# A change to a kernel

A Trainium2 kernel in raw Bass. Each change is traced through the code before it is run; then its result is given, and at the end why.

## The inputs

From the reference program:

~~~python
kernel_name = 'mk_xattn_ffn_d1_seqx_r8_2c07eb'
~~~

The reference program's inputs, by name, type and shape:

~~~text
x: float32 [16, 56, 256]
ctx_512: float32 [16, 1500, 64]
L0_xattn_Wq: float32 [256, 256]
L0_xattn_Wkv_expand: float32 [512, 64]
L0_xattn_Wout: float32 [256, 256]
L0_ffn_w_gate: float32 [1024, 256]
L0_ffn_w_up: float32 [1024, 256]
L0_ffn_w_down: float32 [256, 1024]
~~~

## The kernel

This version passes the check below. Parts that the changes do not touch are left out, as marked.

~~~python
from contextlib import ExitStack
from concourse import mybir
F32, BF16, F16 = mybir.dt.float32, mybir.dt.bfloat16, mybir.dt.float16
ALU = mybir.AluOpType
ACT = mybir.ActivationFunctionType
AX_X = mybir.AxisListType.X
P = 128
EPS = 1e-5
NEG = -3.0e38
MAGIC = 1.5 * 2.0 ** 23
CODED = MAGIC + 0x4600
NT_SLOT0 = 8
GU0 = NT_SLOT0
# ... lines 14 to 42 stand in the diff
           ('gpsimd', 'gpsimd'), ('vector', 'vector')]
FINISHER = ['gpsimd', 'gpsimd', 'gpsimd', 'gpsimd', 'gpsimd', 'vector', 'vector']
def xattn_ffn(nc, x, ctx_512, wq, wkv, wout, w_gate, w_up, w_down, out):
    B, S, C = x.shape
    L = ctx_512.shape[2]
    I = w_gate.shape[0]
    HD = 16
    R = 3
    NB = 4
    NH = C // HD
    T = B * S
    NT = T // P
    HALVES = C // P
    NP = B // 2
    PJ = NP // 2
    Q = 64
    RH = Q // HD
    HV = HD + 1
    CT = 2 * 2 * S
    KT = PJ * 2 * S
# ... lines 63 to 67 left out
    WN = I * C
    WF = WN // P
    PIECE = 1024
    NPIECE = WF // PIECE
    SCALE = float(HD) ** -0.5
    assert T % P == 0 and S <= Q and HALVES == 2 and NG == 2 and KT <= 512 and NT == 7 and L == Q and NP == GU0
# ... lines 74 to 82 stand in the diff
    for t in range(NT):
# ... lines 84 to 96 stand in the diff
    with ExitStack() as ctx:
        def sb(name, shape, dt=F32):
            return ctx.enter_context(nc.sbuf_tensor(name, shape, dt))
        def sem(name):
            return ctx.enter_context(nc.semaphore(name))
        x_sb = sb("x_sb", [P, NT, C])
        ctx_sb = sb("ctx_sb", [2 * S, PJ, 2, L])
        wq_sb = sb("wq_sb", [P, HALVES, C])
        wkv_in_sb = sb("wkv_in_sb", [P, 4, L])
        wkv_sb = sb("wkv_sb", [P, 4, 2, L])
        wo_sb = sb("wo_sb", [P, HALVES, C])
        wf_sb = sb("wf_sb", [P, 3, WF])
        xn_sb = sb("xn_sb", [P, 4, C])
        xnT = sb("xnT", [P, HALVES, T])
        wqT = sb("wqT", [P, HALVES, C])
        woT = sb("woT", [P, HALVES, C])
        wkvT = sb("wkvT", [P, 2 * C])
        ctxT = sb("ctxT", [P, KT + Q - S])
        kT = sb("kT", [P, 2, HALVES, KT])
        k_wide = sb("k_wide", [P, 2, HALVES, RH, KT])
        qT = sb("qT", [P, HALVES, B, Q])
# ... lines 118 to 130 left out
        minus_half = sb("minus_half", [P, 2])
        minus_magic = sb("minus_magic", [P, 1])
        table_in, table_out = sb("table_in", [P, 1]), sb("table_out", [P, 1])
        mean_w = sb("mean_w", [P, P])
        stats = sb("stats", [P, 2 * NT, 6])
        mv = sb("mv", [P, 2 * NT, 2])
        veps = sb("veps", [P, 2 * NT])
        negm = sb("negm", [P, 2 * NT])
        rstd = sb("rstd", [P, 2 * NT])
# ... lines 140 to 159 left out
        MI = [ctx.enter_context(nc.psum_tensor(f"bank{i}", [P, 512], F32)) for i in range(NB)]
        x_in = [sem(f"x_in{i}") for i in range(len(X_PARTS))]
        ctx_in = sem("ctx_in")
        ctx2_in = sem("ctx2_in")
        wkv_in, wq_in, wo_in, wkv_ready = sem("wkv_in"), sem("wq_in"), sem("wo_in"), sem("wkv_ready")
        wf_in = [sem(f"wf_in{i}") for i in range(3)]
        wt_in = [sem(f"wt_in{i}") for i in range(3)]
        out_done = sem("out_done")
        const_ready = sem("const_ready")
        pads_ready = sem("pads_ready")
        max_ready, stats_ready = sem("max_ready"), sem("stats_ready")
        y_amax_ready, y_scale_ready = sem("y_amax_ready"), sem("y_scale_ready")
        h_amax_ready, h_scale_ready = sem("h_amax_ready"), sem("h_scale_ready")
# ... lines 173 to 178 stand in the diff
        scores_written, sub_ready = sem("scores_written"), sem("sub_ready")
        exp_ready, rden_ready = sem("exp_ready"), sem("rden_ready")
        veps_ready, negm_ready, rstd_ready = sem("veps_ready"), sem("negm_ready"), sem("rstd_ready")
        y_ready = sem("y_ready")
        yint_ready = sem("yint_ready")
        asum_ready = sem("asum_ready")
        w_inv_ready = sem("w_inv_ready")
        w_int_ready, tern_ready = sem("w_int_ready"), sem("tern_ready")
        gu_written, silu_ready, h_ready = sem("gu_written"), sem("silu_ready"), sem("h_ready")
        gu_scale_ready = sem("gu_scale_ready")
        table_in_ready = sem("table_in_ready")
        warm_ready = sem("warm_ready")
        o_ready = sem("o_ready")
        r_ready = sem("r_ready")
        hint_ready = {(e, c): sem(f"hint_{e}{c}") for e in ("gpsimd", "vector") for c in range(NG)}
# ... lines 194 to 196 left out
        def wait_read(eng, *jobs):
            for bank in range(NB):
                counts = [misc_no[j] // NB + 1 for j in jobs if misc_no[j] % NB == bank]
                if counts:
                    eng.wait_ge(misc_read[bank], max(counts))
        def misc_read_at(job):
            return misc_read[misc_no[job] % NB], misc_no[job] // NB + 1
# ... lines 204 to 207 left out
        CONSTS = ["ident", "minus_half", "head_mask", "sel", "causal", "ident_h"]
        def const(eng, name):
            eng.wait_ge(const_ready, CONSTS.index(name) + 1)
        def x_part(t):
            return next(i for i, (a, b) in enumerate(X_PARTS) if a <= t < b)
        def widen(eng, ops, slot, engine):
            for c, hf, g in WIDENINGS.get((slot, engine), []):
                j0, j1 = KEY_GROUPS[c][g]
# ... lines 216 to 222 stand in the diff
        x_v = x.rearrange("b s c -> (b s) c").rearrange("(t p) c -> p t c", p=P)
        out_v = out.rearrange("b s c -> (b s) c").rearrange("(t p) c -> p t c", p=P)
        def round_h(eng, ops, engine, t, c):
            if ROUNDER[t][c] != engine:
                return
            eng.wait_ge(r_ready, t + 1)
            if t >= 2:
                eng.wait_ge(misc_written, misc_no[("ht", t - 2)] + 1)
            ops.tensor_scalar(h_int[:, t % 2, c, :], h_sb[:, t % 3, GC * c:GC * c + GC], r_tok[:, 1, t:t + 1], CODED,
# ... lines 232 to 238 stand in the diff
            elif kind == "ctx":
                c, par = divmod(i, 2)
# ... lines 241 to 246 stand in the diff
                eng.dma_start(wq_sb[:, :, :], wq.rearrange("(o p) c -> p o c", p=P)).then_inc(wq_in, 16)
            elif kind == "wo":
                eng.dma_start(wo_sb[:, :, :], wout.rearrange("(o p) c -> p o c", p=P)).then_inc(wo_in, 16)
            else:
                w = (w_gate, w_up, w_down)[i]
                eng.dma_start(wf_sb[:, i, :].rearrange("p (a c) -> p a c", c=w.shape[1]),
                              w.rearrange("(a p) c -> p a c", p=P)).then_inc(wf_in[i], 16)
        def read_misc(eng, copy, job):
            n = misc_no[job]
            kind, i = job[0], job[1]
            bank = MI[n % NB]
            eng.wait_ge(misc_written, n + 1)
            if kind == "wkvT":
                last = copy(wkvT[:, :], bank[:, :])
# ... lines 261 to 275 stand in the diff
                    last = copy(v_wide[:, VB * i:VB * i + VB, :, HV * par:HV * par + HD],
                                bank[:, :].rearrange("p (b h d) -> p b h d", b=VB, d=HD),
                                scale=parity_mask[:, par:par + 1])
            elif kind == "mean":
                last = copy(w_scale[:, i:i + 1], bank[:, 0:1], bias=EPS)
            elif kind == "tr":
                if i >= 2:
                    eng.wait_ge(misc_written, misc_no[("pv", i - 2)] + 1)
                n0 = 4 * 2 * S * job[2]
                last = copy(pT[:, i % 2, n0:n0 + 4 * 2 * S].rearrange("p (m b q) -> p m b q", m=4, b=2),
                            bank[:, :].rearrange("p (m b q) -> p m b q", m=4, b=2)[:, :, :, 0:S])
            elif kind == "aT":
                last = copy(attnT[:, :, 2 * S * i:2 * S * i + 2 * S].rearrange("p i (b q) -> p i b q", b=2),
                            bank[:, 0:C].rearrange("p (i b q) -> p i b q", i=HALVES, b=2)[:, :, :, 0:S])
            elif kind == "xqT":
                codes = bank[:, :].bitcast(F16)[:, 0:C].rearrange("p (i o) -> p i o", i=HALVES)
                last = copy(xqT[:, i, :, :], codes, scale=256.0, bias=-1536.0)
            elif kind == "ht":
                if i >= 2:
                    eng.wait_ge(misc_written, misc_no[("dn", i - 2)] + 1)
                last = copy(hT[:, i % 2, :, :], bank[:, :].bitcast(F16).rearrange("p (c q) -> p c q", c=NC8),
                            scale=256.0, bias=-1536.0)
            last.then_inc(misc_read[n % NB], 1)
        def read_misc_jobs(eng, copy, engine, s):
            for job in misc[s]:
                if reader(job) == engine:
                    read_misc(eng, copy, job)
# ... lines 303 to 316 left out
        def _(pool):
# ... lines 318 to 322 left out
            own = sem("pool_chain")
# ... lines 324 to 336 left out
            done(nc.gpsimd.tensor_tensor(head_mask[:, 0:RH], head_mask[:, 0:RH], head_mask[:, RH:2 * RH], ALU.add))
# ... lines 338 to 341 left out
            link(nc.gpsimd.affine_select(out=causal[0:Q, :], in_=causal[0:Q, :], compare_op=ALU.is_ge, fill=NEG,
                                         base=0, pattern=[[-1, S]], channel_multiplier=1))
            done(nc.gpsimd.affine_select(out=causal[Q:, :], in_=causal[Q:, :], compare_op=ALU.is_ge, fill=NEG,
                                         base=0, pattern=[[-1, S]], channel_multiplier=1))
# ... lines 346 to 382 stand in the diff
                if s in OP_AT:
                    moments_to_factors(NT + OP_AT[s])
            def second_rstd(s):
                if s in OP_AT:
                    power(NT + OP_AT[s])
            def second_layer_norm(s):
                if s in OP_AT:
                    t = OP_AT[s]
# ... lines 391 to 393 left out
                    normalise(NT + t, t, y_sb[:, t % 2, :], yn_ready)
            def round_tokens(s):
                if s in AMAX_AT:
                    t = AMAX_AT[s]
                    pool.wait_ge(y_ready, t + 1)
                    if t >= 2:
                        pool.wait_ge(misc_written, misc_no[("xqT", t - 2)] + 1)
                    nc.gpsimd.tensor_scalar(y_int[:, t % 2, :], y_sb[:, t % 2, :], r_tok[:, 0, t:t + 1], CODED,
                                            ALU.mult, ALU.add).then_inc(yint_ready, 1)
            def round_weights(s):
                for i in range(3 * NPIECE):
                    if s == ROUND_SLOTS[i]:
# ... lines 406 to 408 left out
                        nc.gpsimd.tensor_scalar(piece, piece, w_inv[:, w:w + 1], MAGIC, ALU.mult,
                                                ALU.add).then_inc(w_int_ready, 1)
# ... lines 411 to 414 left out
            def add_residual(s):
                t = s - DN0
                if 0 <= t < NT and FINISHER[t] != "vector":
                    wait_read(pool, ("dn", t))
                    nc.gpsimd.tensor_tensor(o_sb[:, t, :], o_sb[:, t, :], x_sb[:, t, :],
                                            ALU.add).then_inc(o_ready, 1)
# ... lines 421 to 437 left out
        def _(act):
            def load_tables(function):
                nc.scalar.activation(table_out[:, :], table_in[:, :], function)
            for name in ACT_LOADS:
                if name == "tables":
                    act.wait_ge(table_in_ready, 1)
                    load_tables(ACT.Exp)
                else:
# ... lines 446 to 452 stand in the diff
                    act.wait_ge(sub_ready, u + 1)
                    nc.scalar.activation(probs[:, u % R, :, 0:S], probs[:, u % R, :, 0:S],
                                         ACT.Exp).then_inc(exp_ready, 1)
# ... lines 456 to 466 stand in the diff
                    read_misc(act, copy, ("tr", u, 0))
                    read_misc(act, copy, ("tr", u, 1))
            def sum_magnitudes(s):
                if s in ABS_SLOTS:
                    w = ABS_SLOTS.index(s)
# ... lines 472 to 474 left out
            def ternary_signs(s):
                for i in range(3 * NPIECE):
                    if s == SIGN_SLOTS[i]:
# ... lines 478 to 482 left out
            def silu_gate(s, c):
                t = s - GU0
                if 0 <= t < NT:
# ... lines 486 to 490 left out
                    nc.scalar.activation(g_sb[:, t % 2, GC * c:GC * c + GC], SC[:, j % 4, :], ACT.Silu,
                                         scale=s_out[:, 0, t:t + 1]).then_inc(silu_ready, 1)
            def read_gated(s):
                if 0 <= s - HT0 < NT:
                    read_misc(act, copy, ("ht", s - HT0))
            def scale_down_product(s):
                t = s - DN0
                if 0 <= t < NT and FINISHER[t] != "vector":
                    n = misc_no[("dn", t)]
                    act.wait_ge(misc_written, n + 1)
                    act.wait_ge(dn_scale_ready, t + 1)
# ... lines 502 to 519 stand in the diff
        @block.vector
        def _(dve):
            def copy(dst, src, scale=None, bias=None):
                if bias is not None:
                    return nc.vector.tensor_scalar(dst, src, 1.0, bias, ALU.mult, ALU.add)
                if scale is not None:
                    return nc.vector.tensor_scalar(dst, src, scale, 1.0, ALU.mult, ALU.mult)
                return nc.vector.tensor_copy(dst, src)
            nc.vector.memset(table_in[:, :], 0.0).then_inc(table_in_ready, 1)
            nc.vector.memset(warm[:, :], 0.0).then_inc(warm_ready, 1)
            for par in range(2):
                for half in range(2):
                    rows = slice(Q * half, Q * half + Q)
# ... lines 533 to 535 left out
            nc.vector.memset(qT[:, :, :, S:], 0.0)
            nc.vector.memset(ctxT[:, KT:], 0.0)
            nc.vector.memset(pT[:, :, NH // 2 * 2 * S:], 1.0)
            nc.vector.memset(probs[:, :, :, S:], 0.0).then_inc(pads_ready, 1)
            def ln1_moments(first, last):
                for t in range(first, last):
                    dve.wait_ge(x_in[x_part(t)], 16)
                    nc.vector.bn_stats(stats[:, t, :], x_sb[:, t, :]).then_inc(stats_ready, 1)
                for t in range(first, last):
                    dve.wait_ge(stats_ready, t + 1)
                    nc.vector.bn_aggr(mv[:, t, :], stats[:, t, :]).then_inc(mv_ready, 1)
# ... lines 547 to 563 stand in the diff
                u = s
                if u < NP:
                    dve.wait_ge(scores_written, u + 1)
                    nc.vector.tensor_reduce(mx[:, u % R, :].rearrange("p (r h) -> p r h", r=2), scores_of(u), axis=AX_X,
                                            op=ALU.max).then_inc(max_ready, 1)
            def subtract_maxima(s):
                u = s
                if u < NP:
                    dve.wait_ge(max_ready, u + 1)
                    if u >= R:
                        dve.wait_ge(misc_written, misc_no[("tr", u - R, 1)] + 1)
                    nc.vector.tensor_tensor(probs[:, u % R, :, 0:S].rearrange("p (r h) k -> p r h k", r=2),
                                            scores_of(u),
# ... lines 577 to 584 stand in the diff
                    dve.wait_ge(misc_written, n + 1)
                    nc.vector.reciprocal(rden[:, u % 2, :, None], sums[:, :, HD:HV]).then_inc(rden_ready, 1)
                    dve.wait_ge(rden_ready, u + 1)
                    if u >= 2:
                        dve.wait_ge(misc_written, misc_no[("aT", u - 2)] + 1)
                    nc.vector.tensor_tensor(attn[:, u % 2, :].rearrange("p (h d) -> p h d", h=NH), sums[:, :, 0:HD],
# ... lines 591 to 599 stand in the diff
                if s in OP_AT:
                    t = OP_AT[s]
                    n = misc_no[("op", t)]
                    dve.wait_ge(misc_written, n + 1)
                    nc.vector.tensor_tensor(x_sb[:, t, :], MI[n % NB][:, 0:C], x_sb[:, t, :],
                                            ALU.add).then_inc(misc_read[n % NB], 1)
            def second_stats(s):
                if s in OP_AT:
                    t = OP_AT[s]
                    wait_read(dve, ("op", t))
                    nc.vector.bn_stats(stats[:, NT + t, :], x_sb[:, t, :]).then_inc(stats_ready, 1)
            def second_moments(s):
                if s in OP_AT:
                    t = OP_AT[s]
                    dve.wait_ge(stats_ready, NT + t + 1)
                    nc.vector.bn_aggr(mv[:, NT + t, :], stats[:, NT + t, :]).then_inc(mv_ready, 1)
# ... lines 616 to 621 left out
            def token_scales(s):
                if s in AMAX_AT:
                    t = AMAX_AT[s]
                    dve.wait_ge(y_amax_ready, t + 1)
                    nc.vector.tensor_scalar(s_tok[:, 0, t:t + 1], amax[:, 0, t:t + 1], 1.0 / 127.0, EPS,
                                            ALU.mult, ALU.add).then_inc(y_scale_ready, 1)
# ... lines 628 to 632 left out
            def gate_up_scales(s):
                if s in AMAX_AT:
# ... lines 635 to 637 left out
                    nc.vector.tensor_tensor(s_out[:, 0:2, t], w_scale[:, 0:2], s_tok[:, 0, t:t + 1].to_broadcast([P, 2]),
                                            ALU.mult).then_inc(gu_scale_ready, 1)
# ... lines 640 to 644 left out
            def gate_times_up(s, c):
                t = s - GU0
                if 0 <= t < NT:
# ... lines 648 to 653 left out
                    nc.vector.scalar_tensor_tensor(h_sb[:, t % 3, cols], SC[:, j % 4, :], s_out[:, 1, t:t + 1],
                                                   g_sb[:, t % 2, cols], ALU.mult, ALU.mult).then_inc(h_ready, 1)
# ... lines 656 to 661 left out
            def gated_scales(s):
                t = s - GU0
                if 0 <= t < NT:
                    dve.wait_ge(h_amax_ready, t + 1)
                    nc.vector.tensor_scalar(s_tok[:, 1, t:t + 1], amax[:, 1, t:t + 1], 1.0 / 127.0, EPS,
                                            ALU.mult, ALU.add).then_inc(h_scale_ready, 1)
            def invert_gated_scales(s):
                t = s - GU0
                if 0 <= t < NT:
# ... lines 671 to 673 left out
                    nc.vector.tensor_tensor(s_out[:, 2, t:t + 1], s_tok[:, 1, t:t + 1], w_scale[:, 2:3],
                                            ALU.mult).then_inc(dn_scale_ready, 1)
# ... lines 676 to 679 left out
            def add_down_product(s):
                t = s - DN0
                if 0 <= t < NT:
                    if FINISHER[t] != "vector":
                        return
                    n = misc_no[("dn", t)]
                    dve.wait_ge(misc_written, n + 1)
                    dve.wait_ge(dn_scale_ready, t + 1)
# ... lines 688 to 694 stand in the diff
                read_misc_banks(s)
                first_moments(s)
                token_scales(s)
                invert_token_scales(s)
                add_attention(s)
                second_stats(s)
                gate_up_scales(s)
                second_moments(s)
# ... lines 703 to 709 stand in the diff
                second_stats(s)
                gate_up_scales(s)
# ... lines 712 to 717 stand in the diff
                gated_scales(s)
                invert_gated_scales(s)
                round_gated(s, 0)
# ... lines 721 to 723 left out
        def _(pe):
            def mm(*a, **k):
                return nc.tensor.matmul(*a, **k)
            def take_bank(job):
                n = misc_no[job]
# ... lines 729 to 731 left out
            def write_values(i):
                jobs = [("v", i), ("v", i + 2)]
                assert misc_no[jobs[1]] == misc_no[jobs[0]] + 1
                wait_read(pe, ("wkvT", 0), ("ctxT", 0))
                pe.wait_ge(pads_ready, 1)
                both = [take_bank(job) for job in jobs]
                wv = wkvT[:, C:2 * C].rearrange("l (h e d) -> l e h d", e=2, d=HD)
                for b in range(VB):
                    c0 = S * (VB * i + b)
                    for half in range(2):
                        rows = slice(Q * half, Q * half + Q)
                        for par in range(2):
                            last = mm(both[half][Q * par:Q * par + Q, P * b:P * b + P], ctxT[rows, c0:c0 + Q],
                                      wv[rows, par, :, :], start=True, stop=True)
                            if b == VB - 1 and par == 1:
                                last.then_inc(misc_written, 1)
            def write_misc(job):
                kind, i = job[0], job[1]
# ... lines 750 to 753 left out
                bank = take_bank(job)
                if kind == "wkvT":
                    const(pe, "ident")
                    pe.wait_ge(wkv_ready, 1)
                    for o in range(4):
                        last = nc.tensor.transpose(bank[:, P * o:P * o + P],
                                                   wkv_sb[:, o, :, :].rearrange("p e l -> p (e l)"), ident[:, :])
                elif kind == "ctxT":
                    pe.wait_ge(ctx_in, 32)
                    pe.wait_ge(ctx2_in, 32)
                    for j in range(PJ):
# ... lines 765 to 774 stand in the diff
                    for a in range(HALVES):
                        for o in range(HALVES):
# ... lines 777 to 793 stand in the diff
                    last = mm(bank[:, 0:1], mean_w[:, :], asum[:, i:i + 1], start=True, stop=True)
                elif kind == "xqT":
                    pe.wait_ge(yint_ready, i + 1)
                    const(pe, "ident_h")
                    codes = y_int[:, i % 2, :].bitcast(F16)
                    for a in range(HALVES):
                        last = nc.tensor.transpose(bank[:, :].bitcast(F16)[:, P * a:P * a + P],
                                                   codes[:, 2 * P * a:2 * P * a + 2 * P:2], ident_h[:, :])
                last.then_inc(misc_written, 1)
            def scores(s):
                u = s
                if u >= NP:
                    return
                c, j = divmod(u, PJ)
                b = 2 * (u % 2)
                if u >= 2:
                    pe.wait_ge(sub_ready, u - 1)
# ... lines 811 to 818 stand in the diff
                for r in range(2):
                    rows = slice(Q * r, Q * r + Q)
                    for par in range(2):
                        out_ = SC[Q * par:Q * par + Q, b + r, 0:2 * CT].rearrange("p (h k) -> p h k", k=S)
                        mm(out_, sel[rows, :], causal[rows, None, :].to_broadcast([Q, 2 * RH, S]), start=True, stop=False)
                for hf in range(HALVES):
                    for r in range(2):
                        rows = slice(Q * r, Q * r + Q)
                        for par in range(2):
                            c0 = S * (2 * j + par)
                            out_ = SC[Q * par:Q * par + Q, b + r, CT * hf:CT * hf + CT]
                            last = mm(out_.rearrange("p (h k) -> p h k", k=S), qT[rows, hf, 2 * u + par, :],
                                      k_wide[rows, c, hf, :, c0:c0 + S], start=False, stop=(hf == HALVES - 1))
                last.then_inc(scores_written, 1)
            def transpose_probabilities(s):
                u = s - 1
                if 0 <= u < NP:
                    pe.wait_ge(exp_ready, u + 1)
                    for r in range(2):
                        bank = take_bank(("tr", u, r))
# ... lines 839 to 843 left out
                        last.then_inc(misc_written, 1)
            def products_with_v(s):
                u = s - 1
                if 0 <= u < NP:
                    bank = take_bank(("pv", u))
                    wait_read(pe, ("tr", u, 0), ("tr", u, 1), ("v", u // 2))
                    for m in range(NH // 2):
                        r, hf, e = m // 4, m % 4 // 2, m % 2
                        jp = 4 * hf + 2 * r + e
                        for par in range(2):
                            c0 = 2 * S * m + S * par
# ... lines 855 to 862 stand in the diff
                    for a in range(HALVES):
                        last = nc.tensor.transpose(bank[:, P * a:P * a + P], attn[:, u % 2, P * a:P * a + P], ident[:, :])
                    last.then_inc(misc_written, 1)
            def gate_up(s, c):
                t = s - GU0
                if 0 <= t < NT:
                    for w in range(2):
                        j = 4 * t + 2 * c + w
                        if j == 0:
                            pe.wait_ge(sub_ready, NP)
# ... lines 873 to 893 left out
            def output_projection(s):
                if s in OP_AT:
                    t = OP_AT[s]
                    need = (P * (t + 1) - 1) // (2 * S)
                    bank = take_bank(("op", t))
                    wait_read(pe, ("woT", 0), *[("aT", u) for u in range(need + 1)])
# ... lines 900 to 902 left out
                    last.then_inc(misc_written, 1)
            def transpose_gated(s):
                t = s - HT0
                if 0 <= t < NT:
# ... lines 907 to 914 left out
                    last.then_inc(misc_written, 1)
            def down_projection(s):
                t = s - DN0
                if 0 <= t < NT:
                    bank = take_bank(("dn", t))
# ... lines 920 to 922 left out
                    for c in range(NC8):
                        last = mm(bank[:, 0:C], hT[:, t % 2, c, :], wdT[:, :, c, :],
                                  start=(c == 0), stop=(c == NC8 - 1))
# ... lines 926 to 943 stand in the diff
_INS = ["x", "ctx_512", "L0_xattn_Wq", "L0_xattn_Wkv_expand", "L0_xattn_Wout",
        "L0_ffn_w_gate", "L0_ffn_w_up", "L0_ffn_w_down"]
_OUTS = [((16, 56, 256), "float32")]
# ... lines 947 to 963 left out
~~~

## The check

Each version is built for the chip and then run in the instruction-level simulator with its race detector on. The run must end, and the outputs must be finite and agree with the reference within bounds. A version can fail by a data race, a semaphore race, a deadlock, NaN or inf, wrong values, a read of memory that it has not written, or a refusal by the build. The simulator fills memory that was never written with NaN and refuses most reads of bytes that still belong to an earlier tile.

## Change 1, to the kernel above

~~~diff
--- before.py
+++ after.py
@@ -14,29 +14,33 @@
 HT0 = GU0 + 2
 DN0 = HT0 + 1
 OP_SLOTS = [3, 4, 5, 6, 7, 8, 9]
-AMAX_SLOTS = [4, 5, 6, 7, 8, 9, 10]
-XQ_SLOTS = [5, 6, 7, 8, 9, 10, 11]
-LN1_SLOTS = [0, 0, 1]
-ABS_SLOTS = [0, 1, 2]
-MEAN_SLOTS = [1, 2, 3]
-ROUND_SLOTS = [2, 2, 3, 4, 4, 5]
-SIGN_SLOTS = [3, 3, 4, 5, 5, 6]
+AMAX_SLOTS = [4, 5, 6, 7, 8, 10, 11]
+XQ_SLOTS = [5, 6, 7, 8, 10, 12, 13]
+LN1_SLOTS = {-1: [2], 0: [3], 1: [4], 2: [5], 3: [6]}
+ABS_SLOTS = [1, 2, 3]
+MEAN_SLOTS = [2, 3, 4]
+ROUND_SLOTS = [3, 3, 4, 4, 5, 5]
+SIGN_SLOTS = [4, 4, 5, 5, 6, 6]
 WARM_PRODUCTS = 9
 WARM_MORE = {('wkvT', 0): 3, ('ctxT', 0): 2}
 X_PARTS = [(0, 2), (2, 4), (4, 7)]
 SYNC_LOADS = ['x0', 'ctx0', 'ctx1', 'x1', 'x2', 'f0', 'wo0', 'f1', 'f2']
-ACT_LOADS = ['wkv0', 'wq0', 'ctx2', 'ctx3', 'tables']
-MISC_JOBS = {-1: [('wkvT', 0), ('ctxT', 0), ('wqT', 0), ('k', 0, 0), ('k', 0, 1), ('xT', 0), ('xT', 1), ('q', 0)],
-             0: [('v', 0), ('v', 2), ('xT', 2), ('xT', 3), ('q', 1)],
-             1: [('k', 1, 0), ('k', 1, 1), ('xT', 4), ('xT', 5), ('woT', 0)],
-             2: [('v', 1), ('v', 3), ('q', 2)],
-             3: [('xT', 6)],
-             4: [('q', 3)]}
-VECTOR_READS = [('ctxT', 0), ('xT', 1), ('k', 0, 1), ('woT', 0)]
+ACT_LOADS = ['wkv0', 'wq0', 'ctx2', 'ctx3', 'tables', 'twice']
+K_FIRST, K_REST, K_ALL = (0, 1), (1, 4), (0, 4)
+MISC_JOBS = {-1: [('wkvT', 0), ('ctxT', 0), ('wqT', 0), ('k', 0, K_FIRST, (0, 1)), ('xT', 0), ('q', 0, 1)],
+             0: [('k', 0, K_REST, (0,)), ('k', 0, K_REST, (1,)), ('xT', 1), ('v', 0), ('v', 2), ('q', 1, 2)],
+             1: [('xT', 2), ('xT', 3), ('q', 2, 4)],
+             2: [('k', 1, K_ALL, (0,)), ('k', 1, K_ALL, (1,)), ('v', 1), ('v', 3)],
+             3: [('woT', 0), ('xT', 4), ('xT', 5), ('q', 4, 6)],
+             4: [('xT', 6)],
+             5: [('q', 6, 8)]}
+VECTOR_READS = [('ctxT', 0), ('xT', 1), ('k', 0, K_REST, (1,)), ('woT', 0)]
+EXP_BEHIND = {0: 6}
 KEY_GROUPS = [[(0, 1), (1, 2), (2, 4)], [(0, 2), (2, 4)]]
-WIDENINGS = {(-1, 'vector'): [(0, 0, 0), (0, 1, 0)],
-             (-1, 'gpsimd'): [(0, 0, 1), (0, 1, 1)],
-             (0, 'gpsimd'): [(0, 0, 2), (0, 1, 2)],
+WIDENINGS = {(-1, 'vector'): [(0, 0, 0)],
+             (-1, 'gpsimd'): [(0, 1, 0)],
+             (0, 'gpsimd'): [(0, 0, 1), (0, 1, 1)],
+             (1, 'gpsimd'): [(0, 0, 2), (0, 1, 2)],
              (2, 'gpsimd'): [(1, 0, 0), (1, 1, 0)],
              (3, 'gpsimd'): [(1, 0, 1), (1, 1, 1)]}
 ROUNDER = [('gpsimd', 'gpsimd'), ('gpsimd', 'gpsimd'), ('gpsimd', 'gpsimd'), ('gpsimd', 'gpsimd'), ('gpsimd', 'gpsimd'),
@@ -74,9 +78,13 @@
     SLOTS = DN0 + NT
     OP_AT = {s: t for t, s in enumerate(OP_SLOTS)}
     AMAX_AT = {s: t for t, s in enumerate(AMAX_SLOTS)}
-    for slots in (OP_SLOTS, AMAX_SLOTS, LN1_SLOTS, ABS_SLOTS, MEAN_SLOTS, ROUND_SLOTS, SIGN_SLOTS):
+    for slots in (OP_SLOTS, AMAX_SLOTS, ABS_SLOTS, MEAN_SLOTS, ROUND_SLOTS, SIGN_SLOTS):
         assert slots == sorted(slots)
-    assert len(OP_AT) == len(AMAX_AT) == NT and LN1_SLOTS[-1] < OP_SLOTS[0]
+    assert len(OP_AT) == len(AMAX_AT) == NT
+    DV = 2
+    assert [t for s in sorted(LN1_SLOTS) for t in LN1_SLOTS[s]] == list(range(DV, NT)) and max(LN1_SLOTS) <= OP_SLOTS[0]
+    K_JOBS = [job for s in sorted(MISC_JOBS) for job in MISC_JOBS[s] if job[0] == "k"]
+    Q_JOBS = [job for s in sorted(MISC_JOBS) for job in MISC_JOBS[s] if job[0] == "q"]
     misc = {s: list(MISC_JOBS.get(s, [])) for s in range(-1, SLOTS)}
     for w in range(3):
         misc[MEAN_SLOTS[w]] += [("mean", w)]
@@ -84,13 +92,14 @@
         misc[XQ_SLOTS[t]] += [("xqT", t)]
     misc_no = {job: n for n, job in enumerate(misc[-1])}
     for s in range(SLOTS):
-        at_jobs = [("aT", s - 2)] if 0 <= s - 2 < NP else []
+        at_jobs = [("aT", s - 2)] if 0 <= s - 2 < NP - 1 else []
         tr_jobs = [("tr", s - 1, 0), ("tr", s - 1, 1)] if 0 <= s - 1 < NP else []
         op_jobs = [("op", OP_AT[s])] if s in OP_AT else []
         pv_jobs = [("pv", s - 1)] if 0 <= s - 1 < NP else []
         ht_jobs = [("ht", s - HT0)] if 0 <= s - HT0 < NT else []
         dn_jobs = [("dn", s - DN0)] if 0 <= s - DN0 < NT else []
-        for job in at_jobs + tr_jobs + misc[s] + op_jobs + pv_jobs + ht_jobs + dn_jobs:
+        at_last = [("aT", NP - 1)] if s == NP else []
+        for job in at_jobs + tr_jobs + misc[s] + op_jobs + pv_jobs + at_last + ht_jobs + dn_jobs:
             misc_no[job] = len(misc_no)
     def reader(job):
         return "vector" if job in VECTOR_READS else "scalar"
@@ -173,6 +182,7 @@
         dn_scale_ready = sem("dn_scale_ready")
         mv_ready = sem("mv_ready")
         xn_ready, yn_ready = sem("xn_ready"), sem("yn_ready")
+        veps_first, rstd_first, xn_first = sem("veps_first"), sem("rstd_first"), sem("xn_first")
         kw_ready = [[sem(f"kw_ready{c}{g}") for g in range(len(KEY_GROUPS[c]))] for c in range(2)]
         misc_written = sem("misc_written")
         misc_read = [sem(f"misc_read{i}") for i in range(NB)]
@@ -216,7 +226,7 @@
                 cols = slice(2 * S * j0, 2 * S * j1)
                 n = 2 * S * (j1 - j0)
                 const(eng, "head_mask")
-                wait_read(eng, ("k", c, hf))
+                wait_read(eng, *[job for job in K_JOBS if job[1] == c and job[2][0] <= j0 < job[2][1] and hf in job[3]])
                 ops.tensor_tensor(k_wide[:, c, hf, :, cols], kT[:, c, hf, None, cols].to_broadcast([P, RH, n]),
                                   head_mask[:, 0:RH, None].to_broadcast([P, RH, n]),
                                   ALU.mult).then_inc(kw_ready[c][g], 1)
@@ -232,7 +242,7 @@
                               ALU.mult, ALU.add).then_inc(hint_ready[engine, c], 1)
         block = ctx.enter_context(nc.Block())
         def load(eng, name):
-            kind, i = name[:-1], int(name[-1])
+            kind, i = (name[:-1], int(name[-1])) if name[-1].isdigit() else (name, 0)
             if kind == "x":
                 a, b = X_PARTS[i]
                 eng.dma_start(x_sb[:, a:b, :], x_v[:, a:b, :]).then_inc(x_in[i], 16)
@@ -241,6 +251,10 @@
                 b0 = 2 * PJ * c + par
                 eng.dma_start(ctx_sb[S * par:S * par + S, :, c, :],
                               ctx_512[b0:2 * PJ * (c + 1):2, 0:S, :].rearrange("b k l -> k b l")).then_inc((ctx_in, ctx2_in)[c], 16)
+            elif kind == "twice":
+                eng.wait_ge(wkv_in, 16)
+                nc.scalar.activation(wkv_sb[:, :, :, :], wkv_in_sb[:, :, None, :].to_broadcast([P, 4, 2, L]),
+                                     ACT.Copy).then_inc(wkv_ready, 1)
             elif kind == "wkv":
                 eng.dma_start(wkv_in_sb[:, :, :], wkv.rearrange("(o p) c -> p o c", p=P)).then_inc(wkv_in, 16)
             elif kind == "wq":
@@ -261,15 +275,19 @@
             elif kind == "ctxT":
                 last = copy(ctxT[:, 0:KT], bank[:, 0:KT])
             elif kind == "k":
-                last = copy(kT[:, i, job[2], :], bank[:, 0:KT])
+                (j0, j1), hfs = job[2:]
+                width = 2 * S * (j1 - j0)
+                last = copy(kT[:, i, hfs[0]:hfs[-1] + 1, 2 * S * j0:2 * S * j1],
+                            bank[:, 0:len(hfs) * width].rearrange("p (i k) -> p i k", i=len(hfs)))
             elif kind in ("wqT", "woT"):
                 last = copy((wqT if kind == "wqT" else woT)[:, :, :],
                             bank[:, :].rearrange("p (i o) -> p i o", i=HALVES))
             elif kind == "xT":
                 last = copy(xnT[:, :, P * i:P * i + P], bank[:, 0:C].rearrange("p (i o) -> p i o", i=HALVES))
             elif kind == "q":
-                last = copy(qT[:, :, 4 * i:4 * i + 4, 0:S],
-                            bank[:, 0:2 * CT].rearrange("p (i b q) -> p i b q", i=HALVES, q=S), scale=SCALE)
+                p0, p1 = job[1:]
+                last = copy(qT[:, :, 2 * p0:2 * p1, 0:S],
+                            bank[:, 0:2 * CT * (p1 - p0) // 2].rearrange("p (i b q) -> p i b q", i=HALVES, q=S), scale=SCALE)
             elif kind == "v":
                 eng.wait_ge(pads_ready, 1)
                 for par in range(2):
@@ -346,37 +364,34 @@
             const(pool, "causal")
             link(nc.gpsimd.memset(ident_h[:, :], 0.0))
             done(diagonal(ident_h[:, :], 0, P))
-            def moments_to_factors(i, n=1):
-                pool.wait_ge(mv_ready, i + n)
-                nc.gpsimd.tensor_scalar(veps[:, i:i + n], mv[:, i:i + n, 1], 1.0, EPS,
-                                        ALU.mult, ALU.add).then_inc(veps_ready, n)
-                nc.gpsimd.tensor_scalar(negm[:, i:i + n], mv[:, i:i + n, 0], -1.0, 1.0,
-                                        ALU.mult, ALU.mult).then_inc(negm_ready, n)
-            def power(i, n=1):
-                pool.wait_ge(veps_ready, i + n)
-                nc.gpsimd.tensor_tensor(rstd[:, i:i + n], veps[:, i:i + n], minus_half[:, 0:n],
-                                        ALU.pow).then_inc(rstd_ready, n)
+            def moments_to_factors(i):
+                pool.wait_ge(mv_ready, i + 1)
+                nc.gpsimd.tensor_scalar(veps[:, i:i + 1], mv[:, i:i + 1, 1], 1.0, EPS,
+                                        ALU.mult, ALU.add).then_inc(veps_ready, 1)
+                nc.gpsimd.tensor_scalar(negm[:, i:i + 1], mv[:, i:i + 1, 0], -1.0, 1.0,
+                                        ALU.mult, ALU.mult).then_inc(negm_ready, 1)
+            def power(i):
+                pool.wait_ge(veps_ready, i + 1 - DV)
+                nc.gpsimd.tensor_tensor(rstd[:, i:i + 1], veps[:, i:i + 1], minus_half[:, 0:1],
+                                        ALU.pow).then_inc(rstd_ready, 1)
             def normalise(i, t, dst, ready):
-                pool.wait_ge(negm_ready, i + 1)
-                pool.wait_ge(rstd_ready, i + 1)
+                pool.wait_ge(negm_ready, i + 1 - DV)
+                pool.wait_ge(rstd_ready, i + 1 - DV)
                 nc.gpsimd.tensor_scalar(dst, x_sb[:, t, :], negm[:, i:i + 1], rstd[:, i:i + 1],
                                         ALU.add, ALU.mult).then_inc(ready, 1)
-            def ln1(t):
-                if t >= 4:
-                    pool.wait_ge(misc_written, misc_no[("xT", t - 4)] + 1)
-                normalise(t, t, xn_sb[:, t % 4, :], xn_ready)
-            for t in range(0, 4, 2):
-                moments_to_factors(t, 2)
-                power(t, 2)
-                ln1(t)
-                ln1(t + 1)
+            def first_layer_norm(s):
+                for t in LN1_SLOTS.get(s, []):
+                    moments_to_factors(t)
+                    power(t)
+                    if t >= 4:
+                        pool.wait_ge(misc_written, misc_no[("xT", t - 4)] + 1)
+                    normalise(t, t, xn_sb[:, t % 4, :], xn_ready)
+            for t in range(DV):
+                pool.wait_ge(veps_first, t + 1)
+                nc.gpsimd.tensor_tensor(rstd[:, t:t + 1], veps[:, t:t + 1], minus_half[:, 0:1],
+                                        ALU.pow).then_inc(rstd_first, 1)
+            first_layer_norm(-1)
             widen(pool, nc.gpsimd, -1, "gpsimd")
-            def first_layer_norm(s):
-                for i, at in enumerate(LN1_SLOTS):
-                    if s == at:
-                        moments_to_factors(4 + i)
-                        power(4 + i)
-                        ln1(4 + i)
             def widen_k(s):
                 widen(pool, nc.gpsimd, s, "gpsimd")
             def second_variance(s):
@@ -446,7 +461,9 @@
                     load(act, name)
             def copy(dst, src, scale=1.0, bias=0.0):
                 return nc.scalar.activation(dst, src, ACT.Copy, scale=scale, bias=bias)
-            read_misc_jobs(act, copy, "scalar", -1)
+            for job in misc[-1]:
+                if reader(job) == "scalar":
+                    read_misc(act, copy, job)
             def exponentials(s):
                 u = s
                 if 0 <= u < NP:
@@ -456,11 +473,13 @@
             def load_silu_tables(s):
                 if s == NP - 1:
                     load_tables(ACT.Silu)
-            def read_misc_banks(s):
-                read_misc_jobs(act, copy, "scalar", s)
-            def read_attention(s):
-                if 0 <= s - 2 < NP:
-                    read_misc(act, copy, ("aT", s - 2))
+            def read_misc_banks(s, first, last):
+                jobs = [job for job in misc[s] if reader(job) == "scalar"]
+                for job in jobs[first:last]:
+                    read_misc(act, copy, job)
+            def read_attention(u):
+                if 0 <= u < NP:
+                    read_misc(act, copy, ("aT", u))
             def read_probabilities(s):
                 u = s - 1
                 if 0 <= u < NP:
@@ -502,18 +521,22 @@
                     nc.scalar.activation(o_sb[:, t, :], MI[n % NB][:, 0:C], ACT.Copy,
                                          scale=s_out[:, 2, t:t + 1]).then_inc(misc_read[n % NB], 1)
             for s in range(NT_SLOT0):
-                read_attention(s)
+                read_attention(s - 2)
                 read_probabilities(s)
+                read_misc_banks(s, 0, EXP_BEHIND.get(s, 0))
                 exponentials(s)
-                read_misc_banks(s)
+                read_misc_banks(s, EXP_BEHIND.get(s, 0), None)
                 ternary_signs(s)
                 sum_magnitudes(s)
                 load_silu_tables(s)
             for s in range(NT_SLOT0, SLOTS):
-                read_attention(s)
+                if s == NT_SLOT0:
+                    read_attention(s - 2)
                 read_probabilities(s)
-                read_misc_banks(s)
+                read_misc_banks(s, 0, None)
                 silu_gate(s, 0)
+                if s == NT_SLOT0:
+                    read_attention(s - 1)
                 silu_gate(s, 1)
                 read_gated(s)
                 scale_down_product(s)
@@ -547,17 +570,22 @@
             def scores_of(u):
                 b = 2 * (u % 2)
                 return SC[:, b:b + 2, 0:2 * CT].rearrange("p r (h k) -> p r h k", k=S)
-            ln1_moments(0, 2)
-            dve.wait_ge(wkv_in, 16)
-            nc.vector.tensor_copy(wkv_sb[:, :, :, :],
-                                  wkv_in_sb[:, :, None, :].to_broadcast([P, 4, 2, L])).then_inc(wkv_ready, 1)
-            read_misc(dve, copy, ("ctxT", 0))
-            ln1_moments(2, 4)
-            nc.vector.memset(mean_w[:, :], 1.0 / WN).then_inc(pads_ready, 1)
+            for t in range(DV):
+                ln1_moments(t, t + 1)
+                dve.wait_ge(mv_ready, t + 1)
+                nc.vector.tensor_scalar(veps[:, t:t + 1], mv[:, t, 1:2], 1.0, EPS,
+                                        ALU.mult, ALU.add).then_inc(veps_first, 1)
+            for t in range(DV):
+                dve.wait_ge(rstd_first, t + 1)
+                nc.vector.tensor_scalar(xn_sb[:, t, :], x_sb[:, t, :], mv[:, t, 0:1], rstd[:, t:t + 1],
+                                        ALU.subtract, ALU.mult).then_inc(xn_first, 1)
             for job in misc[-1]:
-                if reader(job) == "vector" and job != ("ctxT", 0):
+                if reader(job) == "vector":
                     read_misc(dve, copy, job)
             widen(dve, nc.vector, -1, "vector")
+            nc.vector.memset(mean_w[:, :], 1.0 / WN).then_inc(pads_ready, 1)
+            for t in LN1_SLOTS[-1]:
+                ln1_moments(t, t + 1)
             def read_misc_banks(s):
                 read_misc_jobs(dve, copy, "vector", s)
             def score_maxima(s):
@@ -577,8 +605,7 @@
                                             mx[:, u % R, :].rearrange("p (r h) -> p r h", r=2)[:, :, :, None]
                                             .to_broadcast([P, 2, NH // 2, S]),
                                             ALU.subtract).then_inc(sub_ready, 1)
-            def divide_by_sums(s):
-                u = s - 2
+            def divide_by_sums(u):
                 if 0 <= u < NP:
                     n = misc_no[("pv", u)]
                     sums = MI[n % NB][:, 0:NH * HV].rearrange("p (h d) -> p h d", h=NH)
@@ -591,9 +618,8 @@
                                             rden[:, u % 2, :, None].to_broadcast([P, NH, HD]),
                                             ALU.mult).then_inc(misc_read[n % NB], 1)
             def first_moments(s):
-                for i, at in enumerate(LN1_SLOTS):
-                    if s == at:
-                        ln1_moments(4 + i, 5 + i)
+                for t in LN1_SLOTS.get(s, []):
+                    ln1_moments(t, t + 1)
             def widen_k(s):
                 widen(dve, nc.vector, s, "vector")
             def add_attention(s):
@@ -688,7 +714,7 @@
                     nc.vector.scalar_tensor_tensor(o_sb[:, t, :], MI[n % NB][:, 0:C], s_out[:, 2, t:t + 1],
                                                    x_sb[:, t, :], ALU.mult, ALU.add).then_inc(misc_read[n % NB], 1)
             for s in range(NT_SLOT0):
-                divide_by_sums(s)
+                divide_by_sums(s - 2)
                 score_maxima(s)
                 token_maxima(s)
                 subtract_maxima(s)
@@ -703,7 +729,8 @@
                 invert_weight_scale(s)
                 widen_k(s)
             for s in range(NT_SLOT0, SLOTS):
-                divide_by_sums(s)
+                if s == NT_SLOT0:
+                    divide_by_sums(s - 2)
                 token_maxima(s)
                 add_attention(s)
                 token_scales(s)
@@ -712,6 +739,8 @@
                 invert_token_scales(s)
                 second_moments(s)
                 read_misc_banks(s)
+                if s == NT_SLOT0:
+                    divide_by_sums(s - 1)
                 gate_times_up(s, 0)
                 gate_times_up(s, 1)
                 gated_maxima(s)
@@ -765,10 +794,13 @@
                         last = nc.tensor.transpose(bank[:, 2 * S * j:2 * S * j + 2 * S], ctx_sb[:, j, :, :].rearrange("p c l -> p (c l)"),
                                                    ident[0:2 * S, 0:2 * S])
                 elif kind == "k":
-                    hf = job[2]
                     rows = slice(Q * i, Q * i + Q)
+                    (j0, j1), hfs = job[2:]
+                    n = 2 * S * (j1 - j0)
                     wait_read(pe, ("wkvT", 0), ("ctxT", 0))
-                    last = mm(bank[:, 0:KT], wkvT[rows, P * hf:P * hf + P], ctxT[rows, 0:KT], start=True, stop=True)
+                    for k, hf in enumerate(hfs):
+                        last = mm(bank[:, n * k:n * k + n], wkvT[rows, P * hf:P * hf + P],
+                                  ctxT[rows, 2 * S * j0:2 * S * j1], start=True, stop=True)
                 elif kind in ("wqT", "woT"):
                     pe.wait_ge(wq_in if kind == "wqT" else wo_in, 16)
                     w = wq_sb if kind == "wqT" else wo_sb
@@ -777,17 +809,22 @@
                             last = nc.tensor.transpose(bank[:, C * a + P * o:C * a + P * o + P],
                                                        w[:, o, P * a:P * a + P], ident[:, :])
                 elif kind == "xT":
-                    pe.wait_ge(xn_ready, i + 1)
+                    if i < DV:
+                        pe.wait_ge(xn_first, i + 1)
+                    else:
+                        pe.wait_ge(xn_ready, i + 1 - DV)
                     for a in range(HALVES):
                         last = nc.tensor.transpose(bank[:, P * a:P * a + P], xn_sb[:, i % 4, P * a:P * a + P],
                                                    ident[:, :])
                 elif kind == "q":
-                    t = (CT * (i + 1) - 1) // P
+                    p0, p1 = job[1:]
+                    n = 2 * S * (p1 - p0)
+                    t = (2 * S * p1 - 1) // P
                     wait_read(pe, ("wqT", 0), *[("xT", n) for n in range(t + 1)])
                     for o in range(HALVES):
                         for a in range(HALVES):
-                            last = mm(bank[:, CT * o:CT * o + CT], wqT[:, a, P * o:P * o + P],
-                                      xnT[:, a, CT * i:CT * i + CT], start=(a == 0), stop=(a == HALVES - 1))
+                            last = mm(bank[:, n * o:n * o + n], wqT[:, a, P * o:P * o + P],
+                                      xnT[:, a, 2 * S * p0:2 * S * p1], start=(a == 0), stop=(a == HALVES - 1))
                 elif kind == "mean":
                     pe.wait_ge(pads_ready, 2)
                     pe.wait_ge(asum_ready, i + 1)
@@ -811,8 +848,7 @@
                 if u == 0:
                     const(pe, "causal")
                     pe.wait_ge(pads_ready, 1)
-                if u % 2 == 0:
-                    wait_read(pe, ("q", u // 2))
+                wait_read(pe, *[job for job in Q_JOBS if job[1] == u])
                 for g, (j0, _) in enumerate(KEY_GROUPS[c]):
                     if j0 == j:
                         pe.wait_ge(kw_ready[c][g], HALVES)
@@ -855,8 +891,7 @@
                             last = mm(bank[Q * par:Q * par + Q, 2 * HV * jp:2 * HV * jp + 2 * HV], pT[:, u % 2, c0:c0 + Q],
                                       v_wide[:, 2 * u + par, jp, :], start=True, stop=True)
                     last.then_inc(misc_written, 1)
-            def transpose_attention(s):
-                u = s - 2
+            def transpose_attention(u):
                 if 0 <= u < NP:
                     bank = take_bank(("aT", u))
                     wait_read(pe, ("pv", u))
@@ -926,18 +961,21 @@
                     last.then_inc(misc_written, 1)
             for s in range(NT_SLOT0):
                 scores(s)
-                transpose_attention(s)
+                transpose_attention(s - 2)
                 transpose_probabilities(s)
                 misc_products(s)
                 output_projection(s)
                 products_with_v(s)
             for s in range(NT_SLOT0, SLOTS):
-                transpose_attention(s)
+                if s == NT_SLOT0:
+                    transpose_attention(s - 2)
                 transpose_probabilities(s)
                 misc_products(s)
                 output_projection(s)
                 products_with_v(s)
                 gate_up(s, 0)
+                if s == NT_SLOT0:
+                    transpose_attention(s - 1)
                 gate_up(s, 1)
                 transpose_gated(s)
                 down_projection(s)
~~~

### Trace

1. Hunks in order.
 - Slot tables: AMAX, XQ, LN1 (now a dict), ABS, MEAN, ROUND and SIGN. `k` jobs carry key ranges, `q` jobs carry pair ranges, and WIDENINGS moves.
 - Asserts and `DV = 2`. Numbering puts `("aT", 7)` after `pv(7)` in slot 8.
 - New semaphores `veps_first`, `rstd_first`, `xn_first`.
 - `widen` waits by range. `load` gains "twice", so ACT writes `wkv_sb`. `k` and `q` copies get new shapes.
 - Pool: layer norm 1 for t >= 2 only, counts shifted by DV. ACT: `EXP_BEHIND`, `aT` late. DVE: tiles 0 and 1 normalised there.
 - PE: `k`, `xT`, `q`, score waits, `aT(7)` between the two gate halves.

2. Constants: S=56, C=256, NP=8, PJ=4, KT=448, CT=224, GU0=8, HT0=10, DN0=11, SLOTS=18. New asserts: sorted LN1 keys give 2,3,4,5,6 = range(2,7), and max key 3 <= OP_SLOTS[0] = 3. All slot lists are sorted and both maps have 7 keys.

3. `k` shapes. K_FIRST: n=112, two matmuls at columns 0 and 112 of one bank. The second `start=True` clears only has_written bits, and the Trainium skill's PSUM page says the data stays; each group is a single matmul, so nothing accumulates afterwards. K_REST: n=336; K_ALL: 448, both within 512. The copy to `kT[:, i, hfs[0]:hfs[-1] + 1, ...]` is [P,2,112], [P,1,336] or [P,1,448], matching its source.

4. `q` shapes. (0,1): n=112, t=111//128=0. (1,2): t=223//128=1. (2,4): t=447//128=3. (4,6): t=671//128=5. (6,8): t=895//128=6. The widest output is 2*224=448 columns. The read length `2 * CT * (p1 - p0) // 2` is 224 or 448, as written. The comprehension's `n` is local, so the outer n survives.

5. Do scores wait for enough? `job[1] == u` fires at u=0,1,2,4,6. u=3,5,7 are covered by the wait one step earlier on the same PE queue. The jobs sit in slots -1,0,1,3,5, each ahead of `scores(u)`.
 Keys: `kw_ready[0][0]` gets one increment from DVE and one from Pool, and the wait is for 2, the full total, so neither alone meets it. Group (1,2) is widened in slot 0, (2,4) in slot 1, c=1 in slots 2 and 3, before u=1,2,4,6.

6. Layer norm of tiles 0 and 1. `mv` is written by bn_aggr; `dve.wait_ge(mv_ready, t + 1)` precedes the veps write. Pool waits `veps_first` t+1, writes rstd, increments `rstd_first`; DVE waits it and computes (x - mean) * rstd from two fp32 [P,1] scalars. `minus_half` is covered by `const(pool, "causal")`. `negm` columns 0 and 1 stay unwritten; no printed line reads them. PE's `xT` waits `xn_first` for i<2.

7. Shifted counts. t=2: veps_ready becomes 1 and `power` waits 2+1-2=1. t=6 waits 5. Second norm i=7: waits 6, after five first-norm increments plus one. Pool must therefore run t=6 before i=7, and both fall in slot 3. On DVE `first_moments(s)` is printed ahead of `second_stats(s)`, so stats_ready and mv_ready count correctly. Pool's slot loop is in lines left out, so its call order cannot be read; its functions are defined with `first_layer_norm` first, and the `<=` assert admits the tie. This stays an uncertainty, not a fault.

8. `xn_sb` reuse: xn(4), slot 1, waits `xT(0)`; xn(5) waits `xT(1)` from slot 0; xn(6), slot 3, waits `xT(2)` from slot 1. `add_attention(t)` overwrites `x_sb`: op(t) needs aT for those tokens, hence their q, their xT and the norm that read x. The chain orders Pool's read.

9. Startup cycle? Numbers: wkvT 0, ctxT 1, wqT 2, k 3, xT0 4, q 5. ACT waits wkv_in, runs "twice" and increments `wkv_ready`. The name has no digit, so `load` picks kind "twice". DVE waits `rstd_first` from Pool, which depends only on constants and `veps_first`. DVE then reads ctxT, and k(3) becomes writable. DVE's widen waits ACT's read of 3. Pool meanwhile waits mv_ready 3, which DVE gives after its widen; that widen waits on nothing of Pool's beyond constants. No cycle.

10. Slot 0: k 6, k 7, xT1 8, v 9 and 10, q 11. ACT reads 6, 9, 10, 11 ahead of exp(0), since `EXP_BEHIND` 6 exceeds its four jobs. q(11) needs bank 3 freed by DVE's read of 7 and xT1 read by DVE; DVE reads both after subtract(0), which needs only `scores(0)`, issued earlier on PE. PE's tr(0) waits exp(0) in slot 1, after 11 is written. It drains.

11. Middle, slot 3: aT(1) 27, tr 28 and 29, woT 30, xT4 31, xT5 32, q 33, mean 34, op 35, pv 36. 30 takes the bank of pv(1) 26, freed by divide(1) at the head of DVE's slot; 34 waits DVE's read of woT; 35 and 36 wait ACT's reads of 31 and 32. xn(5) comes from Pool slot 2. Free of cycles.

12. Slot 8: PE order aT6, tr7 twice, xqT3, op5, pv7, gate half 0, aT7, gate half 1; the numbering matches it, so `misc_written` counts hold. `divide_by_sums(7)` on DVE precedes `gate_times_up(8, 0)` and waits pv7, which precedes the gate matmuls. ACT reads aT7 between silu halves, matching PE. op(6), slot 9, needs aT7 and finds it. Slot 9 has no second copy, by the `s == NT_SLOT0` guards.

13. Late quantisation: xqT(4,5,6) at slots 10,12,13 precede their gate slots 12,13,14. Rounding at 8,10,11 precedes each; `y_int` reuse waits xqT(t-2), at slots 7,8,10. `y_sb`: norm(6), slot 9, follows rounding of 4 in slot 8. Weights: abs 1,2,3, mean 2,3,4, round from 3,4,5, sign from 4,5,6 stay strictly staged.

14. Weighing: no printed line gives a race, a cycle or a wrong index. The riskiest new access is the slot-3 tie of tile 6's first norm with tile 0's second; DVE's printed order closes its half, Pool's half is unseen. The next riskiest is DVE's read of `rstd`, closed by `dve.wait_ge(rstd_first, t + 1)`. The forecast is a pass, with a hang as the main alternative.

Verdict before the run: it passes the check (chance of passing: 84 in 100).

### Result

The version passed the check.

## Why change 1 passed

A near version failed with a data race:

~~~text
RaceCondition: Single-core race (core 0)
READ(xnT) without proper synchronization with prior op WRITE(xnT) which is Activation instruction #10, but this READ is only synchronized with Activation instructions through #9.
Prior Instruction I-351 : ACT Activation wait:S[misc_written]>=5 out=[dt.float32@xnT_set:[[1792, 128], [896, 2], [1, 128]]] in=[dt.float32@bank0_set:[[512, 128], [1, 256]], 0, 1, 0] func=ActivationFunctionType.Copy  update:S[misc_read0]++1
[cut]
~~~

From that version to this one:

~~~diff
--- before.py
+++ after.py
@@ -277,7 +277,7 @@
             elif kind == "k":
                 (j0, j1), hfs = job[2:]
-                n = 2 * S * (j1 - j0)
+                width = 2 * S * (j1 - j0)
                 last = copy(kT[:, i, hfs[0]:hfs[-1] + 1, 2 * S * j0:2 * S * j1],
-                            bank[:, 0:len(hfs) * n].rearrange("p (i k) -> p i k", i=len(hfs)))
+                            bank[:, 0:len(hfs) * width].rearrange("p (i k) -> p i k", i=len(hfs)))
             elif kind in ("wqT", "woT"):
                 last = copy((wqT if kind == "wqT" else woT)[:, :, :],
~~~

The easiest place to break is the "k" branch of `read_misc`. The function opens with `n = misc_no[job]` and ends with `last.then_inc(misc_read[n % NB], 1)`, so nothing between may rebind `n`. This version names the key width `width`.

The near version wrote `n = 2 * S * (j1 - j0)`. That gives 112, 336 or 448, all multiples of 4, so every "k" read raised `misc_read[0]`. The source stayed right, because `bank = MI[n % NB]` had already run.

The first "k" job is number 3 and should raise `misc_read[3]`. `("xT", 0)` is number 4, so `wait_read` for it asks `misc_read[0]` for 4 // 4 + 1 = 2. The read of `("wkvT", 0)` gives 1 and the misplaced "k" increment gives 2, before the xT copy has finished. The "q" matmul may then read `xnT` too early.

The message fits. Its write to `xnT` waits `misc_written>=5`, which is job 4, reads bank0 and updates `misc_read0`. The read is ordered only through Activation instruction #9, likely the "k" copy. The rule comes from the code: a reader's increment must go to the semaphore chosen by the job number. In the passing version only the xT copy itself can supply that second count.

On a chip. No chip run of this version is shown, and a pass in the simulator leaves that open.

The trace in hindsight. The trace never reached the line that the near version broke. Step 3 checked the shapes of the "k" copy, and step 4 closed the reuse of `n` in the PE's "q" branch ("the outer n survives"). Neither followed `n` in `read_misc` to `misc_read[n % NB]`, on which the bank arguments of steps 10 and 11 depend. Step 14 ranked the slot-3 tie as riskiest instead. Step 7 left Pool's call order open because its slot loop is left out; the pass shows that the order works in the run made. Steps 9 to 12 found no cycle, and the run ended.

To carry over. When a branch added to a shared helper introduces a local name, check whether a later line of the helper still uses that name, above all as a semaphore index. Here the rebinding left the copied data right and moved only the increment.
